# A change to a kernel

A Trainium2 kernel in Tile for eight cores. Each change is traced through the code before it is run; then its result is given, and at the end why.

## The inputs

From the reference program:

~~~python
kernel_name = 'mk_macaron_d1_jaxref_r8_b0f5b7'
~~~

The reference program's inputs, by name, type and shape, before any split over the cores:

~~~text
L0_attn_x: bfloat16 [16, 256, 128]
L0_attn_W_attn: bfloat16 [128, 384]
L0_attn_b_attn: bfloat16 [384]
L0_attn_W_proj: bfloat16 [128, 128]
L0_attn_b_proj: bfloat16 [128]
L0_ffn_Wg: bfloat16 [16, 128]
L0_ffn_bg: bfloat16 [16]
L0_ffn_Wgu: bfloat16 [16, 128, 256]
L0_ffn_bgu: bfloat16 [16, 256]
L0_ffn_Wd: bfloat16 [16, 128, 128]
L0_ffn_bd: bfloat16 [16, 128]
~~~

## The kernel

This version passes the check below.

~~~python
import heapq
import math
from contextlib import ExitStack
import concourse.bass as bass
import concourse.tile as tile
from concourse import mybir
import concourse.dve_ops as dve_ops
from concourse.masks import make_identity
from concourse.libnrt import PhysicalAddress, get_dma_mask_from_physical, logical_to_physical_core_id
A = mybir.AluOpType
F = mybir.ActivationFunctionType
BF = mybir.dt.bfloat16
F32 = mybir.dt.float32
I32 = mybir.dt.int32
POOL = mybir.EngineType.Pool
NE = 16
NH = 16
G = 2
ALPHA = 1.702
SMAX = ALPHA * 7.0 / (1.0 + math.exp(-ALPHA * 7.0))
XLAT = 170
SLAT = {"DVE": 120, "ACT": 120, "POOL": 120, "PE": 0, "SP": 0}
LEAD = (16000, 0)
HEAD = 15000
CAPS = {"pz": 4, "sm": 2, "acc": 2, "s": 8, "up": 8, "ur": 8, "s2": 8, "gt": 8, "gc": 6, "pT": 8}
UP_ON_ACT = (1, 3)
GT_ON_POOL = (0, 2)
GC_ON_POOL = ()
GB_ON_PE = ()
CW_ON_PE = ((1, 1),)
TAB = 1283
TICK, PHASE, WARM = 3413, 0, 12
def input_shard_spec():
    return {"L0_attn_x": (("core_a", "core_b", "hbm"), None, None)}
class VT:
    def __init__(self, cls, make, users=0):
        self.cls, self.make, self.left, self.t = cls, make, users, None
class Sched:
    def __init__(self):
        self.ops = []
        self.writers = {}
        self.bias = 0
    def op(self, eng, cost, fn, r=(), w=(), alloc=(), free=(), table=None, lat=0, pri=0):
        i = len(self.ops)
        deps = sorted({x for k in r for x in self.writers[k]})
        for k in w:
            self.writers.setdefault(k, []).append(i)
        for v in free:
            v.left += 1
        self.ops.append(dict(eng=eng, cost=cost, fn=fn, deps=deps, alloc=alloc, free=free, table=table, lat=lat, bias=self.bias + pri))
        return i
    def edge(self, o, d):
        if o["eng"] == d["eng"] and not o["lat"]:
            return o["cost"] + SLAT[o["eng"]]
        return o["cost"] + o["lat"] + XLAT
    def order(self):
        ops = self.ops
        n = len(ops)
        succ = [[] for _ in range(n)]
        for i, o in enumerate(ops):
            for d in o["deps"]:
                succ[d].append(i)
        path = [0] * n
        for i in reversed(range(n)):
            o = ops[i]
            path[i] = max([self.edge(o, ops[j]) + path[j] for j in succ[i]], default=o["cost"] + o["lat"])
        key = [-(path[i] + ops[i]["bias"]) for i in range(n)]
        ndep = [len(o["deps"]) for o in ops]
        ready_at = [0] * n
        free_slots = dict(CAPS)
        engines = ["PE", "DVE", "ACT", "POOL", "SP"]
        now = {e: 0 for e in engines}
        waiting = {e: [] for e in engines}
        for i in range(n):
            if not ndep[i]:
                waiting[ops[i]["eng"]].append(i)
        events, seq, done = [], [], 0
        table = "silu"
        cols = {}
        t = 0
        start = [0] * n
        while done < n:
            progressed = False
            for e in engines:
                if now[e] > t:
                    continue
                best = None
                for i in waiting[e]:
                    o = ops[i]
                    if ready_at[i] > t:
                        continue
                    if any(v.t is None and free_slots.get(v.cls, 1) <= 0 for v in o["alloc"]):
                        continue
                    k = key[i] + (TAB if o["table"] and o["table"] != table else 0)
                    if best is None or k < best[0]:
                        best = (k, i)
                if best is None:
                    continue
                i = best[1]
                o = ops[i]
                waiting[e].remove(i)
                for v in o["alloc"]:
                    if v.t is None:
                        v.t = True
                        if v.cls in free_slots:
                            free_slots[v.cls] -= 1
                c = o["cost"]
                if e == "PE":
                    k = int((t + PHASE) // TICK)
                    if cols.get(k - 1, 0) < 3060:
                        c *= 1.6
                    cols[k] = cols.get(k, 0) + o["cost"] / 0.52
                if o["table"] and o["table"] != table:
                    c += TAB
                    table = o["table"]
                start[i] = t
                now[e] = t + c
                heapq.heappush(events, (t + c, i, 1))
                heapq.heappush(events, (t + c, -1, 0))
                seq.append(i)
                done += 1
                progressed = True
            if progressed:
                continue
            if not events:
                raise RuntimeError("no instruction can start: " + str([(e, len(waiting[e])) for e in engines]))
            t = max(t, events[0][0])
            while events and events[0][0] <= t:
                _, i, kind = heapq.heappop(events)
                if kind == 1:
                    o = ops[i]
                    for v in o["free"]:
                        v.left -= 1
                        if v.left == 0 and v.cls in free_slots:
                                            free_slots[v.cls] += 1
                    for j in succ[i]:
                        at = t - o["cost"] + self.edge(o, ops[j])
                        ready_at[j] = max(ready_at[j], at)
                        ndep[j] -= 1
                        if ndep[j] == 0:
                            waiting[ops[j]["eng"]].append(j)
                            heapq.heappush(events, (max(ready_at[j], t), -1, 0))
        self.start = start
        self.span = max(now.values())
        self.load = {e: sum(o["cost"] for o in ops if o["eng"] == e) for e in engines}
        return seq
    def issue(self):
        seq = self.order()
        for o in self.ops:
            for v in o["alloc"]:
                v.t = None
        for i in seq:
            o = self.ops[i]
            for v in o["alloc"]:
                if v.t is None:
                    v.t = v.make()
            o["fn"]()
def kernel(tc, ins, outs):
    nc = tc.nc
    x_in = ins["L0_attn_x"]
    W_attn, b_attn = ins["L0_attn_W_attn"], ins["L0_attn_b_attn"]
    W_proj, b_proj = ins["L0_attn_W_proj"], ins["L0_attn_b_proj"]
    Wg, bg = ins["L0_ffn_Wg"], ins["L0_ffn_bg"]
    Wgu, bgu = ins["L0_ffn_Wgu"], ins["L0_ffn_bgu"]
    Wd, bd = ins["L0_ffn_Wd"], ins["L0_ffn_bd"]
    out = outs[0]
    with ExitStack() as st:
        cst = st.enter_context(tc.tile_pool(name="cst", bufs=1))
        wk = st.enter_context(tc.tile_pool(name="wk", bufs=2))
        pp = st.enter_context(tc.tile_pool(name="pp", bufs=3, space=bass.MemoryType.PSUM))
        dr = st.enter_context(tc.tile_pool(name="dr", bufs=1, space=bass.MemoryType.DRAM))
        every = cst.tile([128, 8, G, 256], BF, name="every")
        xb = cst.tile([128, G, 2, 128], BF, name="xb")
        for g in range(G):
            nc.sync.dma_start(out=xb[:, g], in_=x_in[g].rearrange("(p i) c -> p i c", i=2))
        wgu = cst.tile([128, NE, 256], BF, name="wgu")
        wd = cst.tile([128, NE, 128], BF, name="wd")
        wg_s = cst.tile([16, 128], BF, name="wg_s")
        bgu_s = cst.tile([128, 256], BF, name="bgu_s")
        nc.vector.memset(bgu_s[:].bitcast(F32), 0.0)
        bd_s = cst.tile([16, 128], BF, name="bd_s")
        bgr = cst.tile([1, 16], BF, name="bgr")
        wqkv = cst.tile([128, 384], BF, name="wqkv")
        wpr = cst.tile([128, 128], BF, name="wpr")
        bat = cst.tile([3, 128], BF, name="bat")
        bpr = cst.tile([1, 128], BF, name="bpr")
        nc.scalar.dma_start(out=wg_s[:], in_=Wg[:, :])
        nc.scalar.dma_start(out=bgu_s[0:16, :], in_=bgu[:, :])
        for i in range(4):
            nc.sync.dma_start(out=wgu[:, 4 * i:4 * i + 4, :], in_=Wgu[4 * i:4 * i + 4].rearrange("e h f -> h e f"))
        nc.scalar.dma_start(out=bgr[:], in_=bg[None, :])
        nc.scalar.dma_start(out=bd_s[:], in_=bd[:, :])
        for i in range(2):
            nc.sync.dma_start(out=wd[:, 8 * i:8 * i + 8, :], in_=Wd[8 * i:8 * i + 8].rearrange("e f h -> f e h"))
        nc.sync.dma_start(out=wqkv[:], in_=W_attn[:, :])
        nc.sync.dma_start(out=bat[:], in_=b_attn.rearrange("(a b) -> a b", a=3))
        nc.sync.dma_start(out=wpr[:], in_=W_proj[:, :])
        nc.sync.dma_start(out=bpr[:], in_=b_proj[None, :])
        S = Sched()
        op = S.op
        def ps(cls, shape, dt=F32):
            return VT(cls, lambda: pp.tile(shape, dt, name=cls, bufs=CAPS[cls]))
        def ring(cls, shape, dt=BF):
            return VT(cls, lambda: wk.tile(shape, dt, name=cls, bufs=CAPS[cls]))
        def sb(name, shape, dt=F32):
            return cst.tile(shape, dt, name=name)
        V, SC, GP, TE, SP = nc.vector, nc.scalar, nc.gpsimd, nc.tensor, nc.sync
        def dve(cols, rate=1.04):
            return 65 + cols * rate
        def pe(cols):
            return max(30, cols * 0.52)
        idf = sb("idf", [128, 128])
        idb = sb("idb", [128, 128], BF)
        GP.memset(idf[:], 0.0)
        GP.affine_select(out=idf[:], in_=idf[:], compare_op=A.not_equal, fill=1.0, base=0, pattern=[[-1, 128]], channel_multiplier=1)
        nhalf = sb("nhalf", [128, 2])
        GP.memset(nhalf[:], -0.5)
        zeros = sb("zeros", [128, 512], BF)
        V.memset(zeros[:].bitcast(F32), 0.0)
        warm = sb("warm", [1, 8])
        V.memset(warm[:], 0.0)
        SC.activation(warm[:], warm[:], F.Silu)
        ones = sb("ones", [1, 128], BF)
        V.memset(ones[:], 1.0)
        hmask = sb("hmask", [128, 4])
        va = [sb(f"va{g}", [128, 2, 16, 9], BF) for g in range(G)]
        for g in range(G):
            GP.memset(va[g][:, :, :, 8:9], 1.0)
        GP.memset(every[:].rearrange("p a b c -> p (a b c)").bitcast(F32), 0.0)
        wgT = sb("wgT", [128, 16], BF)
        buT = sb("buT", [128, 16])
        bgT = sb("bgT", [128, 16])
        sel = sb("sel", [128, 16], BF)
        bdx = sb("bdx", [16, 128], BF)
        bvw = bgu_s[:].rearrange("p (f two) -> p two f", two=2)
        batT = sb("batT", [128, 4])
        bvT = sb("bvT", [128, 1], BF)
        bpe = sb("bpe", [1, 128], BF)
        cur = []
        def src(name, eng="SP", lat=0):
            op(eng, 0, lambda: None, w=[name], lat=lat)
        def prep_ffn():
            op("DVE", 77, lambda: V.tensor_copy(idb[:], idf[:]), r=["idf"], w=["idb"])
            pt = ps("sm", [128, 512], BF)
            op("PE", 60, lambda: TE.transpose(pt.t[:, 0:16], wg_s[:], idb[0:16, 0:16]), r=["idb", "wg"], w=["pt"], alloc=[pt])
            op("PE", 60, lambda: TE.transpose(pt.t[:, 16:32], bvw[0:16, 1], idb[0:16, 0:16]), r=["idb", "bgu"], w=["pt"], alloc=[pt])
            op("PE", 60, lambda: TE.transpose(pt.t[:, 32:48], bvw[0:16, 0], idb[0:16, 0:16]), r=["idb", "bgu"], w=["pt"], alloc=[pt])
            op("DVE", 80, lambda: V.tensor_scalar(bgT[:], pt.t[:, 32:48], ALPHA, None, op0=A.mult), r=["pt"], w=["bgT"], free=[pt])
            op("DVE", 80, lambda: V.tensor_copy(wgT[:], pt.t[:, 0:16]), r=["pt"], w=["wgT"], free=[pt])
            op("DVE", 80, lambda: V.tensor_scalar(buT[:], pt.t[:, 16:32], 1.0, None, op0=A.add), r=["pt"], w=["buT"], free=[pt])
            op("DVE", 70, lambda: V.tensor_copy(sel[:], idb[:, 0:16]), r=["idb"], w=["sel0"])
            op("DVE", 70, lambda: V.memset(sel[32:33, :], 1.0), r=["sel0"], w=["sel"])
            op("DVE", 100, lambda: V.memset(bvw[32:33, 1], 1.0), r=["pt"], w=["bv"])
            op("DVE", 100, lambda: V.tensor_scalar(bdx[:], bd_s[:], ALPHA, None, op0=A.mult), r=["bd"], w=["bdx"])
        def prep_att():
            op("DVE", 202, lambda: V.tensor_reduce(hmask[:], idf[:].rearrange("p (j i d) -> p i j d", j=4, i=4), axis=mybir.AxisListType.XY, op=A.add), r=["idf"], w=["hmask"])
            pb = ps("sm", [128, 256])
            for a in range(3):
                op("PE", 40, lambda a=a: TE.matmul(pb.t[:, a:a + 1], lhsT=bat[:], rhs=idb[0:3, a:a + 1], start=True, stop=True), r=["idb", "bat"], w=["pb"], alloc=[pb])
            op("DVE", 70, lambda: V.tensor_copy(batT[:, 0:3], pb.t[:, 0:3]), r=["pb"], w=["batT"], free=[pb])
            op("DVE", 70, lambda: V.tensor_scalar(batT[:, 3:4], pb.t[:, 0:1], 1.0 / math.sqrt(8.0), None, op0=A.mult), r=["pb"], w=["batT"], free=[pb])
            op("DVE", 70, lambda: V.tensor_copy(bvT[:], pb.t[:, 2:3]), r=["pb"], w=["bvT"], free=[pb])
            op("PE", 80, lambda: TE.matmul(pb.t[0:1, 128:256], lhsT=bvT[:], rhs=wpr[:], start=True, stop=True), r=["bvT", "wpr"], w=["pbe"], alloc=[pb])
            op("DVE", 190, lambda: V.tensor_tensor(bpe[:], pb.t[0:1, 128:256], bpr[:], op=A.add), r=["pbe", "bpr"], w=["bpe"], free=[pb])
        def layernorm(k, xt, xtok):
            stats, mv, v, y = sb(k + "stats", [128, 2, 6]), sb(k + "mv", [128, 2, 2]), sb(k + "v", [128, 2]), sb(k + "y", [128, 2])
            xn = sb(k + "xn", [128, 2, 128])
            for i in range(2):
                op("DVE", 202, lambda i=i: V.bn_stats(stats[:, i], xt(i)), r=[xtok], w=[(k, "st", i)])
                op("DVE", 75, lambda i=i: V.bn_aggr(mv[:, i], stats[:, i]), r=[(k, "st", i)], w=[(k, "mv")])
            op("DVE", 70, lambda: V.tensor_scalar(v[:], mv[:, :, 1], 1e-5, None, op0=A.add), r=[(k, "mv")], w=[(k, "v")])
            op("POOL", 664, lambda: GP.tensor_tensor(y[:], v[:], nhalf[:], op=A.pow), r=[(k, "v")], w=[(k, "y")])
            for i in range(2):
                op("DVE", 256, lambda i=i: V.tensor_scalar(xn[:, i], xt(i), mv[:, i, 0:1], y[:, i:i + 1], op0=A.subtract, op1=A.mult), r=[(k, "y")], w=[(k, "xn", i)])
            return xn
        def transpose_x(k, xn, want_f32):
            ptx = ps("sm", [128, 256])
            for i in range(2):
                op("PE", 250, lambda i=i: TE.transpose(ptx.t[:, 128 * i:128 * i + 128], xn[:, i], idf[:]), r=[(k, "xn", i), "idf"], w=[(k, "ptx")], alloc=[ptx])
            xT = sb(k + "xT", [128, 128, 2], BF)
            op("DVE", 331, lambda: V.tensor_copy(xT[:], ptx.t[:, 0:256].rearrange("c (i p) -> c p i", i=2)), r=[(k, "ptx")], w=[(k, "xT")], free=[ptx])
            if not want_f32:
                return xT, None
            xTl = sb(k + "xTl", [128, 128, 2], BF)
            op("DVE", 331, lambda: V.tensor_tensor(xTl[:], ptx.t[:, 0:256].rearrange("c (i p) -> c p i", i=2), xT[:], op=A.subtract), r=[(k, "xT")], w=[(k, "xTl")], free=[ptx])
            return xT, xTl
        def ffn(ph, g, xt, xtok):
            k = f"f{ph}{g}"
            S.bias += HEAD
            xn = layernorm(k, xt, xtok)
            xT3, xTl = transpose_x(k, xn, True)
            xT = xT3[:].rearrange("c p i -> c (p i)")
            xTt = (k, "xT")
            pl = ps("sm", [128, 256])
            for i in range(2):
                def logits(i=i):
                    o = pl.t[:, 16 * i:16 * i + 16]
                    TE.matmul(o, lhsT=ones[:], rhs=bgr[:], start=(i == 0), stop=False, skip_group_check=True)
                    TE.matmul(o, lhsT=xT3[:, :, i], rhs=wgT[:], start=False, stop=False, skip_group_check=True)
                    TE.matmul(o, lhsT=xTl[:, :, i], rhs=wgT[:], start=False, stop=True, skip_group_check=True)
                op("PE", 150, logits, r=["bg", (k, "xT"), (k, "xTl"), "wgT"], w=[(k, "pl")], alloc=[pl])
            m8, hs, dl, th = sb(k + "m8", [128, 2, 8]), sb(k + "hs", [128, 2]), sb(k + "dl", [128, 2, 16]), sb(k + "th", [128, 2, 16])
            cwz = sb(k + "cwz", [128, 128, 2], BF)
            if (ph, g) in CW_ON_PE:
                V.memset(cwz[:].rearrange("c p i -> c (p i)").bitcast(F32), 0.0)
            mk, cw, cwT = sb(k + "mk", [128, 2, 16]), sb(k + "cw", [128, 2, 16], BF), cwz[0:16]
            cwb = wk.tile([128, 16, 256], BF, name="cwb", bufs=4)
            cwd = dr.tile([16, 256], BF, name="cwd" + k)
            c0 = 0.25 / ALPHA
            lg = VT("lg", lambda: pl.t[:, 0:32].rearrange("p (i e) -> p i e", i=2))
            for i in range(2):
                op("DVE", 85, lambda i=i: V.max(m8[:, i], lg.make()[:, i]), r=[(k, "pl")], w=[(k, "m8")], free=[pl])
            op("DVE", 71, lambda: V.tensor_tensor(hs[:], m8[:, :, 0], m8[:, :, 1], op=A.add), r=[(k, "m8")], w=[(k, "hs")])
            op("DVE", 102, lambda: V.scalar_tensor_tensor(dl[:], hs[:].unsqueeze(2).to_broadcast([128, 2, 16]), -0.5, lg.make(), op0=A.mult, op1=A.add), r=[(k, "hs")], w=[(k, "dl")], free=[pl])
            op("ACT", 120, lambda: SC.activation(th[:], dl[:], F.Tanh), r=[(k, "dl")], w=[(k, "th")])
            def mask():
                V.tensor_tensor(mk[:], lg.make(), m8[:, :, 1:2].to_broadcast([128, 2, 16]), op=A.is_ge)
                V.tensor_scalar(mk[:], mk[:], c0, None, op0=A.mult)
            op("DVE", 290, mask, r=[(k, "m8")], w=[(k, "mk")], free=[pl])
            op("DVE", 102, lambda: V.scalar_tensor_tensor(cw[:], th[:], 1.0, mk[:], op0=A.add, op1=A.mult), r=[(k, "th"), (k, "mk")], w=[(k, "cw")])
            pc = ps("sm", [128, 512], BF)
            for i in range(2):
                op("PE", 80, lambda i=i: TE.transpose(pc.t[0:16, 128 * i:128 * i + 128], cw[:, i], idb[:]), r=[(k, "cw"), "idb"], w=[(k, "pc")], alloc=[pc])
            op("DVE", 331, lambda: V.tensor_copy(cwT, pc.t[0:16, 0:256].rearrange("c (i p) -> c p i", i=2)), r=[(k, "pc")], w=[(k, "cwT")], free=[pc])
            if (ph, g) in CW_ON_PE:
                for q in range(8):
                    p = ps("pz", [128, 512])
                    def spread(p=p, q=q):
                        for j in range(2):
                            TE.matmul(p.t[:, 256 * j:256 * j + 256], lhsT=idb[:, 2 * q + j:2 * q + j + 1].to_broadcast([128, 128]), rhs=cwz[:].rearrange("c p i -> c (p i)"), start=True, stop=True)
                    op("PE", pe(512), spread, r=[(k, "cwT"), "idb"], w=[(k, "cwp", q)], alloc=[p])
                    op("ACT", 478, lambda p=p, q=q: SC.copy(cwb[:, 2 * q:2 * q + 2].rearrange("p a b -> p (a b)"), p.t[:]), r=[(k, "cwp", q)], w=[(k, "cwb", q // 4)], free=[p])
            else:
                op("SP", 600, lambda: SP.dma_start(out=cwd[:], in_=cwT.rearrange("c p i -> c (p i)")), r=[(k, "cwT")], w=[(k, "cwd")], lat=2000)
                for q in range(2):
                    op("SP", 600, lambda q=q: SP.dma_start(out=cwb[:, 8 * q:8 * q + 8], in_=cwd[8 * q:8 * q + 8, :].unsqueeze(0).to_broadcast([128, 8, 256])), r=[(k, "cwd")], w=[(k, "cwb", q)], lat=3000)
            S.bias -= HEAD
            acc = ps("acc", [128, 2, 128])
            total = 34
            cnt = [0]
            def accumulate(i, lhsT, rhs):
                cnt[0] += 1
                TE.matmul(acc.t[:, i], lhsT=lhsT, rhs=rhs, start=(cnt[0] == 1), stop=(cnt[0] >= total - 1), skip_group_check=True)
            for i in range(2):
                op("PE", 70, lambda i=i: accumulate(i, cwT[:, :, i], bdx[:]), r=[(k, "cwT"), "bdx"], w=[(k, "acc")], alloc=[acc])
            for u in range(4):
                s, up, s2, gt, gc = [ring(n, [128, 4, 256]) for n in ("s", "up", "s2", "gt", "gc")]
                on_act = u in UP_ON_ACT
                ku = (k, u)
                if on_act:
                    ur = ring("ur", [128, 4, 256])
                for half in range(2):
                    biased = (half == 0 and u in GB_ON_PE) or (half == 1 and on_act)
                    for jj in range(2):
                        e = 4 * u + 2 * jj
                        p = ps("pz", [128, 512])
                        kp = (ku, half, jj)
                        def mm(p=p, e=e, half=half, biased=biased):
                            if biased:
                                TE.matmul(p.t[:].rearrange("p (a b) -> p a b", a=2), lhsT=bvw[:, half], rhs=sel[:, e:e + 2].unsqueeze(2).to_broadcast([128, 2, 256]),
                                          start=True, stop=False, skip_group_check=True)
                            for j in range(2):
                                wv = wgu[:, e + j].rearrange("p (f two) -> p two f", two=2)
                                TE.matmul(p.t[:, 256 * j:256 * j + 256], lhsT=wv[:, half], rhs=xT, start=not biased, stop=True, skip_group_check=biased)
                        op("PE", pe(1024 if biased else 512), mm, r=[xTt, ("wgu", e // 4)] + (["sel", "bv"] if biased else []), w=[kp], alloc=[p])
                        if half == 0 and biased:
                            op("ACT", 478, lambda s=s, p=p, jj=jj: SC.activation(s.t[:, 2 * jj:2 * jj + 2].rearrange("p a b -> p (a b)"), p.t[:], F.Silu, scale=ALPHA),
                               r=[kp], w=[(ku, "s")], alloc=[s], free=[p], table="silu")
                        elif half == 0:
                            for j in range(2):
                                op("ACT", 358, lambda s=s, p=p, jj=jj, j=j, e=e: SC.activation(s.t[:, 2 * jj + j], p.t[:, 256 * j:256 * j + 256], F.Silu, bias=bgT[:, e + j:e + j + 1], scale=ALPHA),
                                   r=[kp, "bgT"], w=[(ku, "s")], alloc=[s], free=[p], table="silu")
                        elif on_act:
                            op("ACT", 478, lambda ur=ur, p=p, jj=jj: SC.copy(ur.t[:, 2 * jj:2 * jj + 2].rearrange("p a b -> p (a b)"), p.t[:]),
                               r=[kp], w=[(ku, "ur")], alloc=[ur], free=[p])
                        else:
                            op("DVE", 602, lambda up=up, p=p, jj=jj, e=e: V.custom_op(dve_ops.TENSOR_ADD_SAT, out=up.t[:, 2 * jj:2 * jj + 2], in0=p.t[:].rearrange("p (b c) -> p b c", b=2),
                                                                                     in1=buT[:, e:e + 2].unsqueeze(2).to_broadcast([128, 2, 256]), s0=8.0, s1=-6.0),
                               r=[kp, "buT"], w=[(ku, "up")], alloc=[up], free=[p])
                if on_act:
                    op("DVE", 335, lambda up=up, ur=ur: V.tensor_scalar(up.t[:], ur.t[:], 8.0, -6.0, op0=A.min, op1=A.max), r=[(ku, "ur")], w=[(ku, "up")], alloc=[up], free=[ur])
                op("DVE", 335, lambda s=s, s2=s2: V.tensor_scalar(s2.t[:], s.t[:], SMAX, None, op0=A.min), r=[(ku, "s")], w=[(ku, "s2")], alloc=[s2], free=[s])
                def mult(on_pool, o, x, y, r, w, yslice, alloc, free):
                    if on_pool:
                        for z in range(2):
                            h = slice(2 * z, 2 * z + 2)
                            op("POOL", 1107, lambda h=h: GP.tensor_tensor(o.t[:, h], x.t[:, h], yslice()[:, h], op=A.mult), r=r, w=w, alloc=alloc, free=free)
                    else:
                        op("DVE", 602, lambda: V.tensor_tensor(o.t[:], x.t[:], yslice(), op=A.mult), r=r, w=w, alloc=alloc, free=free)
                mult(u in GT_ON_POOL, gt, s2, up, [(ku, "s2"), (ku, "up")], [(ku, "gt")], lambda up=up: up.t[:], [gt], [s2, up])
                mult(u in GC_ON_POOL, gc, gt, None, [(ku, "gt"), (k, "cwb", u // 2)], [(ku, "gc")], lambda u=u: cwb[:, 4 * u:4 * u + 4], [gc], [gt])
                def down(gc=gc, u=u):
                    for j in range(4):
                        for i in range(2):
                            accumulate(i, gc.t[:, j].rearrange("f (p i) -> f p i", i=2)[:, :, i], wd[:, 4 * u + j])
                op("PE", 560, down, r=[(ku, "gc"), ("wd", u // 2)], w=[(k, "acc")], alloc=[acc], free=[gc])
            xo = sb("xo" + k, [128, 2, 128], F32 if ph == 0 else BF)
            op("DVE", 340, lambda: V.tensor_tensor(xo[:], acc.t[:], xt(slice(0, 2)), op=A.add), r=[(k, "acc")], w=[(k, "xo")], free=[acc])
            return xo, (k, "xo")
        def attention(g, xt, xtok):
            k = f"a{g}"
            S.bias += HEAD
            xn = layernorm(k, xt, xtok)
            xT3, _ = transpose_x(k, xn, False)
            xT = xT3[:].rearrange("c p i -> c (p i)")
            xTt = (k, "xT")
            sc = 1.0 / math.sqrt(8.0)
            qT, kT, kz = sb(k + "qT", [128, 256], BF), sb(k + "kT", [128, 256], BF), sb(k + "kz", [128, 4, 256], BF)
            pq = ps("pz", [128, 512])
            for h in range(2):
                op("PE", pe(256), lambda h=h: TE.matmul(pq.t[:, 256 * h:256 * h + 256], lhsT=wqkv[:, 128 * h:128 * h + 128], rhs=xT, start=True, stop=True), r=[xTt, "wqkv"], w=[(k, "pq")], alloc=[pq])
            op("DVE", 392, lambda: V.tensor_scalar(kT[:], pq.t[:, 256:512], batT[:, 1:2], None, op0=A.add), r=[(k, "pq"), "batT"], w=[(k, "kT")], free=[pq])
            op("ACT", 357, lambda: SC.activation(qT[:], pq.t[:, 0:256], F.Identity, bias=batT[:, 3:4], scale=sc), r=[(k, "pq"), "batT"], w=[(k, "qT")], free=[pq])
            for i in range(4):
                op("DVE", 196, lambda i=i: V.tensor_scalar(kz[:, i], kT[:], hmask[:, i:i + 1], None, op0=A.mult), r=[(k, "kT"), "hmask"], w=[(k, "kz", i)])
            pv = ps("pz", [128, 512])
            for i in range(2):
                op("PE", pe(128), lambda i=i: TE.matmul(pv.t[:, 128 * i:128 * i + 128], lhsT=xT[:, 128 * i:128 * i + 128], rhs=wqkv[:, 256:384], start=True, stop=True), r=[xTt, "wqkv"], w=[(k, "pv")], alloc=[pv])
            op("DVE", 331, lambda: V.tensor_copy(va[g][:, :, :, 0:8], pv.t[:, 0:256].rearrange("p (i h d) -> p i h d", i=2, d=8)), r=[(k, "pv")], w=[(k, "v")], free=[pv])
            S.bias -= HEAD
            yn, rc, yT = sb(k + "yn", [128, 2, 128], BF), sb(k + "rc", [128, 2, 16, 1]), sb(k + "yT", [128, 128, 2], BF)
            ya = ps("acc", [128, 2, 16, 9])
            for hp in range(8):
                pT = ring("pT", [128, 2, 384])
                heads = [hp + 8 * z for z in range(2)]
                for z, h in enumerate(heads):
                    p = ps("pz", [128, 512])
                    def scores(p=p, h=h):
                        j, i = h // 4, h % 4
                        r = slice(32 * j, 32 * j + 32)
                        TE.matmul(p.t[:, 0:256], lhsT=kz[r, i, 0:128], rhs=qT[r, :], start=True, stop=True, tile_position=(32 * j, 0))
                        TE.matmul(p.t[:, 256:384], lhsT=kz[r, i, 128:256], rhs=qT[r, 128:256], start=True, stop=True, tile_position=(32 * j, 0))
                    op("PE", 260, scores, r=[(k, "kz", h % 4), (k, "qT"), "exp_ok"], w=[(k, "S", h), "S_done"], alloc=[p])
                    op("ACT", 371, lambda p=p, pT=pT, z=z: SC.activation(pT.t[:, z], p.t[:, 0:384], F.Exp), r=[(k, "S", h), "exp_ok"], w=[(k, "e", hp), "exp_done"], alloc=[pT], free=[p], table="exp")
                def causal(pT=pT):
                    dg = pT.t[:].rearrange("p z (a q) -> p z a q", a=3)[:, :, 0:3:2, :]
                    GP.affine_select(out=dg, in_=dg, pattern=[[0, 2], [0, 2], [1, 128]], compare_op=A.is_ge, fill=0.0, base=0, channel_multiplier=-1)
                op("POOL", 579, causal, r=[(k, "e", hp)], w=[(k, "c", hp)], alloc=[pT])
                def pvm(pT=pT, heads=heads):
                    for z, h in enumerate(heads):
                        TE.matmul(ya.t[:, 0, h], lhsT=pT.t[:, z, 0:128], rhs=va[g][:, 0, h], start=True, stop=True)
                        TE.matmul(ya.t[:, 1, h], lhsT=pT.t[:, z, 128:256], rhs=va[g][:, 0, h], start=True, stop=False)
                        TE.matmul(ya.t[:, 1, h], lhsT=pT.t[:, z, 256:384], rhs=va[g][:, 1, h], start=False, stop=True)
                op("PE", 250, pvm, r=[(k, "c", hp), (k, "v")], w=[(k, "ya")], alloc=[ya], free=[pT])
            op("DVE", 265, lambda: V.reciprocal(rc[:], ya.t[:, :, :, 8:9]), r=[(k, "ya")], w=[(k, "rc")], free=[ya])
            op("DVE", 335, lambda: V.tensor_tensor(yn[:].rearrange("p t (h d) -> p t h d", d=8), ya.t[:, :, :, 0:8], rc[:].to_broadcast([128, 2, 16, 8]), op=A.mult), r=[(k, "rc")], w=[(k, "yn")], free=[ya])
            pty = ps("sm", [128, 512], BF)
            for i in range(2):
                op("PE", 100, lambda i=i: TE.transpose(pty.t[:, 128 * i:128 * i + 128], yn[:, i], idb[:]), r=[(k, "yn"), "idb"], w=[(k, "pty")], alloc=[pty])
            op("DVE", 198, lambda: V.tensor_copy(yT[:].rearrange("c p i -> c (p i)"), pty.t[:, 0:256]), r=[(k, "pty")], w=[(k, "yT")], free=[pty])
            po = ps("sm", [128, 256])
            def proj():
                for i in range(2):
                    TE.matmul(po.t[:, 128 * i:128 * i + 128], lhsT=ones[:], rhs=bpe[:], start=(i == 0), stop=False, skip_group_check=True)
                    TE.matmul(po.t[:, 128 * i:128 * i + 128], lhsT=yT[:, :, i], rhs=wpr[:], start=False, stop=True, skip_group_check=True)
            op("PE", 350, proj, r=[(k, "yT"), "wpr", "bpe"], w=[(k, "po")], alloc=[po])
            xo = sb("xo" + k, [128, 2, 128])
            op("DVE", 340, lambda: V.tensor_tensor(xo[:], po.t[:, 0:256].rearrange("p (i c) -> p i c", i=2), xt(slice(0, 2)), op=A.add), r=[(k, "po")], w=[(k, "xo")], free=[po])
            return xo, (k, "xo")
        trash = VT("pz", lambda: pp.tile([128, 512], F32, name="pz", bufs=CAPS["pz"]))
        for i in range(WARM):
            op("PE", 266, lambda i=i: TE.matmul(trash.t[:], lhsT=zeros[:, 0:128], rhs=zeros[:], start=True, stop=True), alloc=[trash], free=[trash], pri=200000, w=["trash"])
        src("idf", lat=1500)
        for n, t in (("x0", 2300), ("x1", 2800), ("wg", 3300), ("bgu", 3500), ("bg", 4000), ("bd", 4500), (("wgu", 0), 3600), (("wgu", 1), 4200), (("wgu", 2), 4900), (("wgu", 3), 5500),
                     (("wd", 0), 6000), (("wd", 1), 6600), ("wqkv", 7200), ("bat", 7800), ("wpr", 8400), ("bpr", 9000)):
            src(n, lat=t)
        S.bias = 60000
        prep_ffn()
        x1 = []
        S.writers["exp_ok"] = []
        for g in range(G):
            S.bias = LEAD[g]
            xo, tok = ffn(0, g, lambda i, g=g: xb[:, g, i], f"x{g}")
            x1.append((xo, tok))
        exp_ok = [i for i, o in enumerate(S.ops) if o["table"] == "silu"]
        S.writers["exp_ok"] = exp_ok
        S.bias = 0
        prep_att()
        x2 = []
        for g in range(G):
            S.bias = LEAD[g]
            xo, tok = attention(g, lambda i, t=x1[g][0]: t[:, i], x1[g][1])
            x2.append((xo, tok))
        exps = S.writers["exp_done"]
        scored = S.writers["S_done"]
        first = len(S.ops)
        for g in range(G):
            S.bias = LEAD[g]
            xo, tok = ffn(1, g, lambda i, t=x2[g][0]: t[:, i], x2[g][1])
            cur.append(xo)
        for o in S.ops[first:]:
            if o["table"] == "silu":
                o["deps"] = sorted(set(o["deps"]) | set(exps))
            if o["alloc"] and o["alloc"][0].cls == "pz":
                o["deps"] = sorted(set(o["deps"]) | set(scored))
        with tc.collective(replica_groups=[list(range(8))], shared_outs=[every[:]], sems=2) as cc:
            with tc.manual_schedule(engines={mybir.EngineType.PE, mybir.EngineType.DVE, mybir.EngineType.Activation, POOL, mybir.EngineType.SP}):
                S.issue()
            for g in range(G):
                for arm in tc.SwitchCoreId([POOL], n=128):
                    chip = arm.logical - arm.logical % 8
                    rank = arm.logical % 8
                    phys = [logical_to_physical_core_id(chip + k, 0, trn_type="TRN2") for k in range(8)]
                    if rank == 0:
                        total = sum(bin(get_dma_mask_from_physical(phys[k], phys[0])).count("1") for k in range(1, 8))
                        cc.wait_entry_barrier(synchronizes=[every[:]])
                        cc.wait_inc(cc.sems[g], total, acquire=[every[:]])
                    else:
                        pa = PhysicalAddress.from_phys(phys[0])
                        cc.remote_dma(every[:, rank, g], cur[g][:].rearrange("p i c -> p (i c)"), remote_sem=cc.sems[g], pid=pa.pnc, routing_id=pa.rid,
                                      dma_engine_mask=get_dma_mask_from_physical(phys[rank], phys[0]))
                nc.sync.dma_start(out=out[g].rearrange("(p i) c -> p (i c)", i=2), in_=cur[g][:].rearrange("p i c -> p (i c)"))
                nc.scalar.dma_start(out=out.rearrange("(r b) (p i) c -> b p r (i c)", b=2, i=2)[g][:, 1:8], in_=every[:, 1:8, g])
~~~

## The check

Each version is built for the chip and then run in the instruction-level simulator with its race detector on. The run must end, and the outputs must be finite and agree with the reference within bounds. A version can fail by a data race, a semaphore race, a deadlock, NaN or inf, wrong values, a read of memory that it has not written, or a refusal by the build. The simulator fills memory that was never written with NaN and refuses most reads of bytes that still belong to an earlier tile. Tile gives a tile its slot at its first write; tiles of one tag take their slots in the order in which the code first writes them, while other ready work may be reordered; a deadlock over slots is found when the kernel is built.

## Change 1, to the kernel above

~~~diff
--- before.py
+++ after.py
@@ -20,14 +20,14 @@
 SMAX = ALPHA * 7.0 / (1.0 + math.exp(-ALPHA * 7.0))
 XLAT = 170
 SLAT = {"DVE": 120, "ACT": 120, "POOL": 120, "PE": 0, "SP": 0}
-LEAD = (16000, 0)
-HEAD = 15000
+LEAD = (6000, 0)
+HEAD = 5000
 CAPS = {"pz": 4, "sm": 2, "acc": 2, "s": 8, "up": 8, "ur": 8, "s2": 8, "gt": 8, "gc": 6, "pT": 8}
 UP_ON_ACT = (1, 3)
 GT_ON_POOL = (0, 2)
 GC_ON_POOL = ()
 GB_ON_PE = ()
-CW_ON_PE = ((1, 1),)
+CW_ON_PE = ()
 TAB = 1283
 TICK, PHASE, WARM = 3413, 0, 12
 def input_shard_spec():
@@ -40,14 +40,14 @@
         self.ops = []
         self.writers = {}
         self.bias = 0
-    def op(self, eng, cost, fn, r=(), w=(), alloc=(), free=(), table=None, lat=0, pri=0):
+    def op(self, eng, cost, fn, r=(), w=(), alloc=(), free=(), table=None, lat=0, pri=0, cols=None):
         i = len(self.ops)
         deps = sorted({x for k in r for x in self.writers[k]})
         for k in w:
             self.writers.setdefault(k, []).append(i)
         for v in free:
             v.left += 1
-        self.ops.append(dict(eng=eng, cost=cost, fn=fn, deps=deps, alloc=alloc, free=free, table=table, lat=lat, bias=self.bias + pri))
+        self.ops.append(dict(eng=eng, cost=cost, fn=fn, deps=deps, alloc=alloc, free=free, table=table, cols=cost / 0.52 if cols is None else cols, lat=lat, bias=self.bias + pri))
         return i
     def edge(self, o, d):
         if o["eng"] == d["eng"] and not o["lat"]:
@@ -109,7 +109,7 @@
                     k = int((t + PHASE) // TICK)
                     if cols.get(k - 1, 0) < 3060:
                         c *= 1.6
-                    cols[k] = cols.get(k, 0) + o["cost"] / 0.52
+                    cols[k] = cols.get(k, 0) + o["cols"]
                 if o["table"] and o["table"] != table:
                     c += TAB
                     table = o["table"]
@@ -211,22 +211,17 @@
             return max(30, cols * 0.52)
         idf = sb("idf", [128, 128])
         idb = sb("idb", [128, 128], BF)
-        GP.memset(idf[:], 0.0)
-        GP.affine_select(out=idf[:], in_=idf[:], compare_op=A.not_equal, fill=1.0, base=0, pattern=[[-1, 128]], channel_multiplier=1)
         nhalf = sb("nhalf", [128, 2])
-        GP.memset(nhalf[:], -0.5)
+        with tc.manual_schedule(engines={POOL}):
+            GP.memset(idf[:], 0.0)
+            GP.affine_select(out=idf[:], in_=idf[:], compare_op=A.not_equal, fill=1.0, base=0, pattern=[[-1, 128]], channel_multiplier=1)
+            GP.memset(nhalf[:], -0.5)
+            GP.memset(every[:].rearrange("p a b c -> p (a b c)").bitcast(F32), 0.0)
         zeros = sb("zeros", [128, 512], BF)
-        V.memset(zeros[:].bitcast(F32), 0.0)
         warm = sb("warm", [1, 8])
-        V.memset(warm[:], 0.0)
-        SC.activation(warm[:], warm[:], F.Silu)
         ones = sb("ones", [1, 128], BF)
-        V.memset(ones[:], 1.0)
-        hmask = sb("hmask", [128, 4])
+        hmask = sb("hmask", [128, 16])
         va = [sb(f"va{g}", [128, 2, 16, 9], BF) for g in range(G)]
-        for g in range(G):
-            GP.memset(va[g][:, :, :, 8:9], 1.0)
-        GP.memset(every[:].rearrange("p a b c -> p (a b c)").bitcast(F32), 0.0)
         wgT = sb("wgT", [128, 16], BF)
         buT = sb("buT", [128, 16])
         bgT = sb("bgT", [128, 16])
@@ -253,7 +248,7 @@
             op("DVE", 100, lambda: V.memset(bvw[32:33, 1], 1.0), r=["pt"], w=["bv"])
             op("DVE", 100, lambda: V.tensor_scalar(bdx[:], bd_s[:], ALPHA, None, op0=A.mult), r=["bd"], w=["bdx"])
         def prep_att():
-            op("DVE", 202, lambda: V.tensor_reduce(hmask[:], idf[:].rearrange("p (j i d) -> p i j d", j=4, i=4), axis=mybir.AxisListType.XY, op=A.add), r=["idf"], w=["hmask"])
+            op("DVE", 202, lambda: V.tensor_reduce(hmask[:], idf[:].rearrange("p (h d) -> p h d", h=16), axis=mybir.AxisListType.X, op=A.add), r=["idf"], w=["hmask"])
             pb = ps("sm", [128, 256])
             for a in range(3):
                 op("PE", 40, lambda a=a: TE.matmul(pb.t[:, a:a + 1], lhsT=bat[:], rhs=idb[0:3, a:a + 1], start=True, stop=True), r=["idb", "bat"], w=["pb"], alloc=[pb])
@@ -269,7 +264,7 @@
                 op("DVE", 202, lambda i=i: V.bn_stats(stats[:, i], xt(i)), r=[xtok], w=[(k, "st", i)])
                 op("DVE", 75, lambda i=i: V.bn_aggr(mv[:, i], stats[:, i]), r=[(k, "st", i)], w=[(k, "mv")])
             op("DVE", 70, lambda: V.tensor_scalar(v[:], mv[:, :, 1], 1e-5, None, op0=A.add), r=[(k, "mv")], w=[(k, "v")])
-            op("POOL", 664, lambda: GP.tensor_tensor(y[:], v[:], nhalf[:], op=A.pow), r=[(k, "v")], w=[(k, "y")])
+            op("POOL", 664, lambda: GP.tensor_tensor(y[:], v[:], nhalf[:], op=A.pow), r=[(k, "v"), "nhalf"], w=[(k, "y")])
             for i in range(2):
                 op("DVE", 256, lambda i=i: V.tensor_scalar(xn[:, i], xt(i), mv[:, i, 0:1], y[:, i:i + 1], op0=A.subtract, op1=A.mult), r=[(k, "y")], w=[(k, "xn", i)])
             return xn
@@ -298,7 +293,7 @@
                     TE.matmul(o, lhsT=ones[:], rhs=bgr[:], start=(i == 0), stop=False, skip_group_check=True)
                     TE.matmul(o, lhsT=xT3[:, :, i], rhs=wgT[:], start=False, stop=False, skip_group_check=True)
                     TE.matmul(o, lhsT=xTl[:, :, i], rhs=wgT[:], start=False, stop=True, skip_group_check=True)
-                op("PE", 150, logits, r=["bg", (k, "xT"), (k, "xTl"), "wgT"], w=[(k, "pl")], alloc=[pl])
+                op("PE", 150, logits, r=["bg", "ones", (k, "xT"), (k, "xTl"), "wgT"], w=[(k, "pl")], alloc=[pl])
             m8, hs, dl, th = sb(k + "m8", [128, 2, 8]), sb(k + "hs", [128, 2]), sb(k + "dl", [128, 2, 16]), sb(k + "th", [128, 2, 16])
             cwz = sb(k + "cwz", [128, 128, 2], BF)
             if (ph, g) in CW_ON_PE:
@@ -405,32 +400,30 @@
             xT = xT3[:].rearrange("c p i -> c (p i)")
             xTt = (k, "xT")
             sc = 1.0 / math.sqrt(8.0)
-            qT, kT, kz = sb(k + "qT", [128, 256], BF), sb(k + "kT", [128, 256], BF), sb(k + "kz", [128, 4, 256], BF)
+            qT, kT, kz = sb(k + "qT", [128, 256], BF), sb(k + "kT", [128, 256], BF), sb(k + "kz", [128, 16, 256], BF)
             pq = ps("pz", [128, 512])
             for h in range(2):
                 op("PE", pe(256), lambda h=h: TE.matmul(pq.t[:, 256 * h:256 * h + 256], lhsT=wqkv[:, 128 * h:128 * h + 128], rhs=xT, start=True, stop=True), r=[xTt, "wqkv"], w=[(k, "pq")], alloc=[pq])
             op("DVE", 392, lambda: V.tensor_scalar(kT[:], pq.t[:, 256:512], batT[:, 1:2], None, op0=A.add), r=[(k, "pq"), "batT"], w=[(k, "kT")], free=[pq])
             op("ACT", 357, lambda: SC.activation(qT[:], pq.t[:, 0:256], F.Identity, bias=batT[:, 3:4], scale=sc), r=[(k, "pq"), "batT"], w=[(k, "qT")], free=[pq])
-            for i in range(4):
+            for i in range(16):
                 op("DVE", 196, lambda i=i: V.tensor_scalar(kz[:, i], kT[:], hmask[:, i:i + 1], None, op0=A.mult), r=[(k, "kT"), "hmask"], w=[(k, "kz", i)])
             pv = ps("pz", [128, 512])
             for i in range(2):
                 op("PE", pe(128), lambda i=i: TE.matmul(pv.t[:, 128 * i:128 * i + 128], lhsT=xT[:, 128 * i:128 * i + 128], rhs=wqkv[:, 256:384], start=True, stop=True), r=[xTt, "wqkv"], w=[(k, "pv")], alloc=[pv])
-            op("DVE", 331, lambda: V.tensor_copy(va[g][:, :, :, 0:8], pv.t[:, 0:256].rearrange("p (i h d) -> p i h d", i=2, d=8)), r=[(k, "pv")], w=[(k, "v")], free=[pv])
+            op("DVE", 331, lambda: V.tensor_copy(va[g][:, :, :, 0:8], pv.t[:, 0:256].rearrange("p (i h d) -> p i h d", i=2, d=8)), r=[(k, "pv"), "va"], w=[(k, "v")], free=[pv])
             S.bias -= HEAD
             yn, rc, yT = sb(k + "yn", [128, 2, 128], BF), sb(k + "rc", [128, 2, 16, 1]), sb(k + "yT", [128, 128, 2], BF)
             ya = ps("acc", [128, 2, 16, 9])
             for hp in range(8):
                 pT = ring("pT", [128, 2, 384])
-                heads = [hp + 8 * z for z in range(2)]
+                heads = [2 * hp + z for z in range(2)]
                 for z, h in enumerate(heads):
                     p = ps("pz", [128, 512])
                     def scores(p=p, h=h):
-                        j, i = h // 4, h % 4
-                        r = slice(32 * j, 32 * j + 32)
-                        TE.matmul(p.t[:, 0:256], lhsT=kz[r, i, 0:128], rhs=qT[r, :], start=True, stop=True, tile_position=(32 * j, 0))
-                        TE.matmul(p.t[:, 256:384], lhsT=kz[r, i, 128:256], rhs=qT[r, 128:256], start=True, stop=True, tile_position=(32 * j, 0))
-                    op("PE", 260, scores, r=[(k, "kz", h % 4), (k, "qT"), "exp_ok"], w=[(k, "S", h), "S_done"], alloc=[p])
+                        TE.matmul(p.t[:, 0:256], lhsT=kz[:, h, 0:128], rhs=qT[:], start=True, stop=True)
+                        TE.matmul(p.t[:, 256:384], lhsT=kz[:, h, 128:256], rhs=qT[:, 128:256], start=True, stop=True)
+                    op("PE", 200, scores, r=[(k, "kz", h), (k, "qT"), "exp_ok"], w=[(k, "S", h), "S_done"], alloc=[p])
                     op("ACT", 371, lambda p=p, pT=pT, z=z: SC.activation(pT.t[:, z], p.t[:, 0:384], F.Exp), r=[(k, "S", h), "exp_ok"], w=[(k, "e", hp), "exp_done"], alloc=[pT], free=[p], table="exp")
                 def causal(pT=pT):
                     dg = pT.t[:].rearrange("p z (a q) -> p z a q", a=3)[:, :, 0:3:2, :]
@@ -441,7 +434,7 @@
                         TE.matmul(ya.t[:, 0, h], lhsT=pT.t[:, z, 0:128], rhs=va[g][:, 0, h], start=True, stop=True)
                         TE.matmul(ya.t[:, 1, h], lhsT=pT.t[:, z, 128:256], rhs=va[g][:, 0, h], start=True, stop=False)
                         TE.matmul(ya.t[:, 1, h], lhsT=pT.t[:, z, 256:384], rhs=va[g][:, 1, h], start=False, stop=True)
-                op("PE", 250, pvm, r=[(k, "c", hp), (k, "v")], w=[(k, "ya")], alloc=[ya], free=[pT])
+                op("PE", 165, pvm, cols=54, r=[(k, "c", hp), (k, "v")], w=[(k, "ya")], alloc=[ya], free=[pT])
             op("DVE", 265, lambda: V.reciprocal(rc[:], ya.t[:, :, :, 8:9]), r=[(k, "ya")], w=[(k, "rc")], free=[ya])
             op("DVE", 335, lambda: V.tensor_tensor(yn[:].rearrange("p t (h d) -> p t h d", d=8), ya.t[:, :, :, 0:8], rc[:].to_broadcast([128, 2, 16, 8]), op=A.mult), r=[(k, "rc")], w=[(k, "yn")], free=[ya])
             pty = ps("sm", [128, 512], BF)
@@ -457,10 +450,18 @@
             xo = sb("xo" + k, [128, 2, 128])
             op("DVE", 340, lambda: V.tensor_tensor(xo[:], po.t[:, 0:256].rearrange("p (i c) -> p i c", i=2), xt(slice(0, 2)), op=A.add), r=[(k, "po")], w=[(k, "xo")], free=[po])
             return xo, (k, "xo")
+        op("DVE", 274, lambda: V.memset(zeros[:].bitcast(F32), 0.0), w=["zeros"], pri=300000)
+        op("DVE", 70, lambda: V.memset(warm[:], 0.0), w=["warm"], pri=300000)
+        op("DVE", 70, lambda: V.memset(ones[:], 1.0), w=["ones"], pri=200000)
+        op("ACT", 1400, lambda: SC.activation(warm[:], warm[:], F.Silu), r=["warm"], w=["warmed"], pri=200000)
+        src("idf", lat=900)
+        src("nhalf", lat=900)
+        op("POOL", 2300, lambda: None, w=["setup"], pri=300000)
+        for g in range(G):
+            op("POOL", 141, lambda g=g: GP.memset(va[g][:, :, :, 8:9], 1.0), w=["va"])
         trash = VT("pz", lambda: pp.tile([128, 512], F32, name="pz", bufs=CAPS["pz"]))
         for i in range(WARM):
-            op("PE", 266, lambda i=i: TE.matmul(trash.t[:], lhsT=zeros[:, 0:128], rhs=zeros[:], start=True, stop=True), alloc=[trash], free=[trash], pri=200000, w=["trash"])
-        src("idf", lat=1500)
+            op("PE", 266, lambda i=i: TE.matmul(trash.t[:], lhsT=zeros[:, 0:128], rhs=zeros[:], start=True, stop=True), r=["zeros"], alloc=[trash], free=[trash], pri=200000, w=["trash"])
         for n, t in (("x0", 2300), ("x1", 2800), ("wg", 3300), ("bgu", 3500), ("bg", 4000), ("bd", 4500), (("wgu", 0), 3600), (("wgu", 1), 4200), (("wgu", 2), 4900), (("wgu", 3), 5500),
                      (("wd", 0), 6000), (("wd", 1), 6600), ("wqkv", 7200), ("bat", 7800), ("wpr", 8400), ("bpr", 9000)):
             src(n, lat=t)
~~~

### Trace

1. Hunks in order.
- Constants: `LEAD`, `HEAD` shrink; `CW_ON_PE` becomes empty, so pair (1,1) takes the DRAM path through `cwd` and `cwb`.
- `op` gains `cols`; `order` adds `o["cols"]` to its clock model.
- Set-up: four Pool instructions (`idf` twice, `nhalf`, `every`) go into `tc.manual_schedule(engines={POOL})`; `zeros`, `warm`, `ones` and `va` memsets leave this place; `hmask` becomes [128,16].
- `prep_att`: the reduce writes 16 columns over d.
- `layernorm`, `logits`, the `va` copy: new tokens "nhalf", "ones", "va".
- Attention: `kz` is [128,16,256], 16 mask ops, heads `2 * hp + z`, full-height matmuls without `tile_position`; `pvm` has a new cost and `cols=54`.
- The moved set-up instructions become ops, and the warm-up matmuls read "zeros".

2. Is every new keyword and token defined before use? `cols=None` is a parameter of `op`, and only `pvm` passes it; the dict stores `cols=cost / 0.52 if cols is None else cols`. The local `cols = {}` in `order` is another name. `self.writers[k]` raises on an unknown token. "zeros", "ones", "warm", "nhalf", "idf" and "va" are all registered before the warm-up loop, `prep_ffn` and the first `ffn` call. "setup" and "warmed" are only written. Closed.

3. Emission follows the simulated order, so a reader without a dependency on its writer could be emitted first and read memory that is not yet written. Each moved write needs its readers listed.
- `zeros`: only the warm-up matmuls, now with `r=["zeros"]`.
- `warm`: the activation has `r=["warm"]`.
- `va[g]` column 8: read by `pvm`, which needs (k,"v"), whose copy needs "va". That token holds both g writers. Columns 0:8 come from the copy.
- `ones`: read by `logits` with the token, and by `proj` with only `r=[(k, "yT"), "wpr", "bpe"]`. Does `proj` follow the memset? yT needs yn, ya, the layer norm and x1; xo of `ffn` needs every write of (k,"acc"), among them the cwT matmuls; cwT needs cw, th, pl, and pl needs "ones". The chain holds.
- `idf` and `nhalf`: really written before `S.issue()` is called, so their empty sources affect only the simulated times.

4. `every`: the memset is traced before `tc.collective(... shared_outs=[every[:]] ...)`, as a Pool instruction after the `nhalf` memset. Remote writes land on rank 0 at 1..7, and the final scalar DMA reads 1:8 after the `cc.wait_inc(... acquire=[every[:]])`. Those lines are untouched, and the memset still precedes the collective in traced order. Inside the new block, `affine_select` on `idf` reads the memset's output; both divide by partition, so each core of the Pool engine reads its own 16 partitions, and Tile records the dependency besides. How `manual_schedule` is built is not printed; the kernel's main body already uses it with dependent instructions.

5. Head masks. `idf[:].rearrange("p (h d) -> p h d", h=16)` is [128,16,8]; reduction over X gives [128,16], one where p // 8 == h. Head 0 selects channels 0..7, head 7 selects 56..63, head 15 selects 120..127. `kz[:, h]` therefore keeps exactly head h's keys, and a contraction over all 128 partitions with `qT[:]` yields that head's score, the other rows adding zero times finite values. The old form contracted 32 rows with a mask of period 32, the same sum. The scalar operand is fp32 [128,1], legal on VectorE.

6. Scores: `p.t[:, 0:256]` from keys 0:128 and all queries, then `p.t[:, 256:384]` from keys 128:256 and queries 128:256. The second `start=True` clears the written-bits of the bank, not its data, as the Trainium skill's PSUM page states; the first region is complete, so nothing is lost. Both writes are on TensorE over full rows, hence no differing row tiles.
   `pT` pieces stay 0:128, 128:256, 256:384. For hp=0 heads are 0,1; hp=3 gives 6,7; hp=7 gives 14,15. All sixteen are covered once, and `h` indexes `kz`, `va` and `ya` alike. Each (k,"kz",h) token exists for h 0..15. `pvm` reads both z through (k,"c",hp), which waits on both writers of (k,"e",hp).

7. `ya` takes 2*16*9*4 = 1152 bytes, one bank. For each head: start at `[0,h]`, start at `[1,h]`, then `start=False` at `[1,h]` directly after. The accumulate finds its bit set, because no other clear falls between, and TensorE matmuls keep program order. Pair order does not matter.

8. Space: `kz` grows by 6144 bytes per g, so the sum is due, in bytes per partition with 32-byte padding.
   wk: five rings of 16384 = 81920; gc 12288; pT 12288; cwb 32768; total 139264.
   cst: `every` to `bpr` 24096; `idf` to `bpe` 4096, giving 28192.
   Per ffn: 3264 besides xo; with xo 4288 in phase 0 and 3776 in phase 1; together 16128.
   Per attention: 1696 + 1024 (qT, kT) + 8192 + yn 512 + rc 128 + yT 512 + xo 1024 = 13088; two give 26176.
   Sum 139264 + 28192 + 16128 + 26176 = 209760. The limit is about 208 KiB usable, leaving about 3,000. It fits, though narrowly; a hidden allocation is not printed. PSUM stays 4+2+2 = 8 banks.

9. Pair (1,1) by DMA: cwT is written on partitions 0..15 for all 256 columns by the copy, stored to `cwd`, then read back twice, q=0 and q=1, covering rows 0..15 of `cwb`. "cwd" has r/w tokens, so emission order holds, and Tile orders the DRAM tile. The unwritten `cwz[16:128]` is read by nobody now: `accumulate` uses `cwT[:, :, i]`, 16 partitions. The fourth `cwb` slot exists (`bufs=4`).

10. Do the new biases deadlock slots? "sm": each holder (pt, pb, ptx, pl, pc, pty, po) is freed by ops that need no further "sm" tile; pb's second matmul reuses pb. "acc": f00 and f01 finish alone; f10 needs attention 0 finished, leaving one slot for ya1. "pz": phase-1 users wait for all scores, scores for all phase-0 silus. Could scores hold all four pz while every pT slot is half full? Heads 2hp and 2hp+1 have equal paths and become ready next to each other, so eight half-full tiles do not arise. Freers start earlier than the alloc they permit, so emission order agrees with Tile's slots.

11. Neighbours of added ops: the DVE memsets touch `zeros`, `warm`, `ones` only; the ACT activation on `warm` carries no `table`, so it stays out of `exp_ok`, and nothing reads it. `zeros` viewed as F32 is [128,256], element aligned. Pool memsets of `va` stay in SBUF.

12. Weighing: no fault was found. The riskiest new access is `proj`'s read of `ones` without a token, closed by the logits op's `"ones"` through cwT, acc and x1. Next is the SBUF sum with about 3,000 bytes left. The forecast is that the check passes, with a refusal over space as the main residual.

Verdict before the run: it passes the check (chance of passing: 86 in 100).

### Result

The version passed the check.

## Why change 1 passed

A near version read memory that it had not written, or went out of bounds:

~~~text
concourse.bass_interp.WorkerFailure: Worker process crashed during simulation: 7 (exit code 1), 8 (exit code 1)
Worker 7 raised RuntimeError: Attempt to read data for sbuf tensor every_105 (id: 6) accessed memory that's uninitialized
(The other workers' errors are in this exception's `raised`, and on stderr.)
~~~

From that version to this one (the hunks that bear on the fault; 9 others are left out):

~~~diff
--- before.py
+++ after.py
@@ -213,8 +213,13 @@
         idb = sb("idb", [128, 128], BF)
         nhalf = sb("nhalf", [128, 2])
+        with tc.manual_schedule(engines={POOL}):
+            GP.memset(idf[:], 0.0)
+            GP.affine_select(out=idf[:], in_=idf[:], compare_op=A.not_equal, fill=1.0, base=0, pattern=[[-1, 128]], channel_multiplier=1)
+            GP.memset(nhalf[:], -0.5)
+            GP.memset(every[:].rearrange("p a b c -> p (a b c)").bitcast(F32), 0.0)
         zeros = sb("zeros", [128, 512], BF)
         warm = sb("warm", [1, 8])
         ones = sb("ones", [1, 128], BF)
-        hmask = sb("hmask", [128, 4])
+        hmask = sb("hmask", [128, 16])
         va = [sb(f"va{g}", [128, 2, 16, 9], BF) for g in range(G)]
         wgT = sb("wgT", [128, 16], BF)
~~~

It holds because each core writes all of its own `every` before it reads it. The risky read is the last one, `in_=every[:, 1:8, g]`, which all eight cores execute. Only rank 0 receives remote data: the other arms run `cc.remote_dma(...)`, which lands on rank 0, and `cc.wait_inc` stands in rank 0's arm alone. On ranks 1 to 7, slots 1 to 7 of the local `every` therefore get no data from any peer.

What fills them is `GP.memset(every[:].rearrange("p a b c -> p (a b c)").bitcast(F32), 0.0)`. Change 1 moves it into `with tc.manual_schedule(engines={POOL}):` and keeps it ahead of the collective. Its span is 8 x 2 x 256 bf16, or 8192 bytes per partition, so the whole tile.

The near version lacks that block, and the lines shown hold no other memset of `every` (nine hunks are not printed). Its message names exactly this tensor: `sbuf tensor every_105` "accessed memory that's uninitialized", on worker 7, with worker 8 failing too. The message does not name the instruction, but the final scalar DMA is the only read of `every` in the printed kernel. The rule, that a read needs an earlier write to the bytes it reads, comes from the check and the message.

On a chip. No chip run of this version is shown, and a pass in the simulator leaves that open.

The trace in hindsight. No single step decided it; step 4 came nearest, keeping the memset ahead of the collective but missing why it is needed. Its words "the final scalar DMA reads 1:8 after the `cc.wait_inc(... acquire=[every[:]])`" are true of the order: the DMA comes after the join of the arms, which pads the count on the other ranks up to rank 0's total. But that padding brings no data, so on ranks 1 to 7 the bytes read are filled by the memset alone, which the step does not say. Step 12 accordingly ranked `proj`'s read of `ones` as riskiest and passed over `every`.

Step 8's bytes recount to 209760, leaving about 3,000; the pass settles that doubt. Step 10's claims that pairs become ready together and that freers start early enough rest on the simulated order without a worked run; the pass shows only that this build found no deadlock.

To carry over. When set-up memsets are moved or dropped in a multi-core kernel, check, for each rank, which write covers every slot that a common read touches, since a remote write fills only the rank that receives it, and a wait or a padded count fills nothing on the others.
